# A change to a kernel

A Trainium2 kernel in raw Bass. Each change is traced through the code before it is run; then its result is given, and at the end why.

## The inputs

From the reference program:

~~~python
kernel_name = 'mk_adj_ffn_d1_adj_r2_2ec9cd'
~~~

The reference program's inputs, by name, type and shape:

~~~text
x: float32 [4096, 128]
adj: int32 [4096, 4096]
L0_gnn_inlayer2: float32 [4096, 128]
L0_gnn_W: float32 [128, 128]
L0_gnn_b: float32 [128]
L0_gnn_w1: float32 [128]
L0_gnn_b1: float32 [1]
L0_gnn_w2: float32 [128]
L0_gnn_b2: float32 [1]
L0_ffn_gate_w: float32 [128, 8]
L0_ffn_gate_b: float32 [8]
L0_ffn_W1: float32 [8, 128, 256]
L0_ffn_b1: float32 [8, 256]
L0_ffn_W2: float32 [8, 256, 128]
L0_ffn_b2: float32 [8, 128]
~~~

## The kernel

This version passes the check below. Parts that the changes do not touch are left out, as marked.

~~~python
from contextlib import ExitStack
import concourse.bass as bass
from concourse import mybir
P = 128
ALU = mybir.AluOpType
ACT = mybir.ActivationFunctionType
F32 = mybir.dt.float32
F16 = mybir.dt.float16
U8 = mybir.dt.uint8
U32 = mybir.dt.uint32
I32 = mybir.dt.int32
AX_X = mybir.AxisListType.X
# ... lines 13 to 16 left out
X_SCALE = 1024.0
W_SCALE = 256.0
C_SCALE = 64.0
def gnn_moe_kernel(nc, x, adj, in2, gnn_w, gnn_b, gnn_w1, gnn_b1, gnn_w2, gnn_b2,
                   gate_w, gate_b, W1, b1, W2, b2, out):
    N, D = x.shape
    E, _, H = W1.shape
    NK = N // P
    ST = 512
    NS = N // ST
    TS = ST // P
    Q = 4
    QJ = N // Q
    NB = QJ // P
    PR = 64
    NP = ST // PR
    PS_ = PR // 32
    SLOTS = 4
    CR = 4
    FC = H // P
    LAG = 3
    assert D == P and NS % 2 == 0 and E % 4 == 0 and FC == 2 and NP == 2 * SLOTS
    with ExitStack() as ctx:
        def sb(name, shape, dt=F32):
            return ctx.enter_context(nc.sbuf_tensor(name, shape, dt))
        def sem(name):
            return ctx.enter_context(nc.semaphore(name))
        bank = ctx.enter_context(nc.psum_tensor("bank", [P, 8, 512], F32))
        stage = sb("stage", [P, SLOTS, PS_, QJ], I32)
        maskT = sb("maskT", [P, 2, ST // 32, NB, 32, 4], U8)
        mask = sb("mask", [P, 2, PS_, QJ], U8)
        g_row = sb("g_row", [P, N])
        Y = sb("Y", [P, NK, D])
        x2 = sb("x2", [P, NK, D])
        share1 = sb("share1", [P, N])
# ... lines 52 to 54 left out
        w1h = sb("w1h", [P, E, H], F16)
        w1l = sb("w1l", [P, E, H], F16)
        w2h = sb("w2h", [P, E * FC, D], F16)
# ... lines 58 to 64 stand in the diff
        x_j = share3[:, :].rearrange("p (k d) -> p k d", d=D)
        w1raw = share3[:, 0:E * H].rearrange("p (e f) -> p e f", e=E)
        w2raw = share3[:, E * H:2 * E * H].rearrange("p (c d) -> p c d", d=D)
        ones = sb("ones", [P, P])
        ident = sb("ident", [P, P])
        ident16 = sb("ident16", [P, P], F16)
        back = sb("back", [P, D + 2])
        W_sb = sb("W_sb", [P, D])
        w_col = sb("w_col", [P, 2])
        b_col = sb("b_col", [P, 1])
        b_rep = sb("b_rep", [P, P])
        gb12 = sb("gb12", [P, 2])
        c12 = sb("c12", [P, 2])
        G = sb("G", [P, 2])
        g1_rep = sb("g1_rep", [P, P])
        f_sb = sb("f_sb", [P, NK, 2])
        nf2 = sb("nf2", [P, NK])
        part_max = sb("part_max", [P, 3])
        all_max = sb("all_max", [P, 3])
        tmp = sb("tmp", [P, 8])
        bias_g = sb("bias_g", [P, 1])
# ... lines 86 to 91 stand in the diff
        ru = sb("ru", [P, NK])
        st1 = sb("st1", [P, NK, 6])
        mv1 = sb("mv1", [P, NK, 2])
        sd1 = sb("sd1", [P, NK])
        rs1 = sb("rs1", [P, NK])
        all_rows = sb("all_rows", [P, D + 1])
        oT = sb("oT", [P, ST])
        fin = sb("fin", [P, TS, D + 1])
        empty = sb("empty", [P, TS])
        rinv = sb("rinv", [P, TS])
        st2 = sb("st2", [P, TS, 6])
        mv2 = sb("mv2", [P, TS, 2])
        sd2 = sb("sd2", [P, TS])
        rs2 = sb("rs2", [P, TS])
        xn2 = sb("xn2", [P, TS, D])
        xs = sb("xs", [P, TS, D])
        diff = sb("diff", [P, TS])
        gate_sb = sb("gate_sb", [P, E])
        gateb_sb = sb("gateb_sb", [P, E])
        order = sb("order", [P, E])
        b1_sb = sb("b1_sb", [E * FC, P])
        b1T = sb("b1T", [P, E * FC])
        b2_sb = sb("b2_sb", [2 * E, D])
        b2h = sb("b2h", [2 * E, D], F16)
        b2l = sb("b2l", [2 * E, D], F16)
        sel = sb("sel", [2 * E, E, P], F16)
        stage32 = stage[:].rearrange("p a b c -> p (a b c)").bitcast(F32)
        h = stage32[:, 0:2 * FC * ST].rearrange("p (r f t) -> p r f t", r=2, f=FC)
        hw = stage32[:, 2 * FC * ST:4 * FC * ST].rearrange("p (r f t) -> p r f t", r=2, f=FC)
        at32 = maskT[:].rearrange("p a b c d e -> p (a b c d e)").bitcast(F32)
# ... lines 122 to 140 stand in the diff
        adj_in = [sem(f"adj_in{i}") for i in range(SLOTS)]
        pool_const = sem("pool_const")
        pool_step = sem("pool_step")
# ... lines 144 to 149 stand in the diff
        f_ready = sem("f_ready")
        f_copied = sem("f_copied")
        pmax_ready = sem("pmax_ready")
        amax_ready = sem("amax_ready")
        bias_ready = sem("bias_ready")
        f1row_ready = sem("f1row_ready")
        grow_ready = sem("grow_ready")
        ru_exp = sem("ru_exp")
# ... lines 158 to 166 stand in the diff
        dve_step = sem("dve_step")
        conv_done = sem("conv_done")
        turned = sem("turned")
        c_ready = sem("c_ready")
        c_used = sem("c_used")
        oT_copied = sem("oT_copied")
        n_ready = sem("n_ready")
        post_step = sem("post_step")
        mv2_ready = sem("mv2_ready")
# ... lines 176 to 185 stand in the diff
        cwt_ready = sem("cwt_ready")
        cwt_copied = sem("cwt_copied")
        h_ready = sem("h_ready")
        gelu_done = sem("gelu_done")
        web_ready = sem("web_ready")
        hw_done = sem("hw_done")
# ... lines 192 to 198 left out
        def need(eng, s, v):
            if not (isinstance(v, int) and v <= 0):
                eng.wait_ge(s, v)
        def by_chunk(t):
            return t.rearrange("(q b a e) d -> q a b e d", q=Q, b=NB, a=32, e=4)
# ... lines 204 to 215 stand in the diff
                need(sp, conv_done, s * NP + p - SLOTS + 1)
                for q in range(Q):
# ... lines 218 to 228 stand in the diff
                sp.wait_ge(out_added, st + 1)
                sp.dma_start(out_v[st], out_sb).then_inc(out_free, 16)
            sp.wait_ge(out_free, 16 * NS + 1)
        @block.gpsimd
        def _(pool):
            pool.memset(ident[:], 0.0).then_inc(pool_step, 1)
            pool.memset(sel[:], 0.0).then_inc(pool_step, 1)
# ... lines 236 to 238 left out
            pool.wait_ge(pool_step, 2)
            pool.affine_select(out=ident[:], in_=ident[:], compare_op=ALU.not_equal, fill=1.0, base=0,
                               pattern=[[-1, P]], channel_multiplier=1).then_inc(pool_step, 1)
            pool.affine_select(out=sel[:], in_=sel[:], compare_op=ALU.not_equal, fill=1.0, base=0,
                               pattern=[[-1, E], [0, P]], channel_multiplier=1).then_inc(pool_step, 1)
            pool.wait_ge(pool_step, 4)
            pool.affine_select(out=sel[:], in_=sel[:], compare_op=ALU.not_equal, fill=1.0, base=-E,
                               pattern=[[-1, E], [0, P]], channel_multiplier=1).then_inc(pool_step, 1)
# ... lines 247 to 249 left out
            pool.tensor_copy(back[:, D:D + 1], ident[:, D - 1:D]).then_inc(pool_step, 1)
            pool.wait_ge(pool_step, 6)
# ... lines 252 to 271 stand in the diff
                     (w_col[:, 1:2], gnn_w2.rearrange("(p a) -> p a", a=1)),
                     (b_col[:], gnn_b.rearrange("(p a) -> p a", a=1)),
                     (gb12[:, 0:1], gnn_b1.rearrange("(p a) -> p a", a=1).partition_broadcast(P)),
                     (gb12[:, 1:2], gnn_b2.rearrange("(p a) -> p a", a=1).partition_broadcast(P)),
# ... lines 276 to 291 stand in the diff
            act.activation(u_col[:], f_sb[:, :, 1], ACT.Exp, bias=bias_u[:]).then_inc(ru_exp, 1)
# ... lines 293 to 311 stand in the diff
            def post_b(s):
# ... lines 313 to 351 stand in the diff
                act.wait_ge(hw_done, j + 1)
                need(act, ffn2_done, j + 1 - HR)
                act.activation(hh[:, e % HR], hw[:, e % 2], ACT.Copy).then_inc(hh_done, 1)
            def copy_y(st):
                act.wait_ge(ffn2_done, (st + 1) * E)
# ... lines 357 to 368 stand in the diff
            copy_y(NS - 1)
        @block.vector
        def _(dve):
            steps = [0, 0]
            def link(ins):
                steps[0] += 1
                ins.then_inc(dve_step, 1)
                dve.wait_ge(dve_step, steps[0])
            dve.memset(ones[:], 1.0)
# ... lines 378 to 407 stand in the diff
            link(tt(tmp[:, 0:1], c12[:, 0:1], c12[:, 1:2], ALU.add))
            tt(tmp[:, 1:2], tmp[:, 0:1], F2, ALU.add)
            link(tt(tmp[:, 2:3], F2, NF2, ALU.add))
            link(tt(tmp[:, 3:4], tmp[:, 1:2], F1, ALU.add))
            link(tt(tmp[:, 4:5], tmp[:, 3:4], tmp[:, 2:3], ALU.max))
            link(dve.tensor_scalar(tmp[:, 5:6], tmp[:, 4:5], STEEP, None, ALU.mult))
# ... lines 414 to 425 stand in the diff
            def turn(s, p, par):
# ... lines 427 to 432 stand in the diff
                def post_link(ins):
                    n[0] += 1
# ... lines 435 to 447 stand in the diff
                for t in range(TS):
                    xt = x2[:, bass.ds(s * TS + t, 1), :].rearrange("p a d -> p (a d)")
                    ins = dve.scalar_tensor_tensor(xs[:, t], fin[:, t, 0:D], rinv[:, t:t + 1], xt, ALU.mult, ALU.add)
# ... lines 451 to 457 stand in the diff
                link_(dve.tensor_tensor(mv2[:, :, 1], st2[:, :, 2], st2[:, :, 5], ALU.add))
                dve.tensor_scalar(mv2[:, :, 0], mv2[:, :, 0], 0.5, None, ALU.mult)
                link_(dve.scalar_tensor_tensor(diff[:], diff[:], 0.25, diff[:], ALU.mult, ALU.mult))
# ... lines 461 to 485 stand in the diff
                        dve.wait_ge(turned, (s + 1) * NP)
                    if first and k == 0:
                        dve.wait_ge(grow_ready, NB)
                    need(dve, c_used, s * NK + k - CR + 1)
                    dve.scalar_tensor_tensor(
                        c[:, k % CR].rearrange("p (s i) -> p s i", i=32),
                        g_row[:, bass.ds(s * ST, ST)].rearrange("p (s i) -> p s i", i=32), r_col[:, k:k + 1],
# ... lines 493 to 549 stand in the diff
                need(dve, ffn2_done, j + 1 - HR)
                dve.tensor_tensor(hl[:, e % HR], hw[:, e % 2], hh[:, e % HR], ALU.subtract).then_inc(hl_done, 1)
# ... lines 552 to 558 stand in the diff
                    weigh(st * E + e, e)
                    if e or not first:
# ... lines 561 to 566 stand in the diff
                experts(st)
            low(NS * E - 1, E - 1)
            add_out(NS - 1)
        @block.tensor
# ... lines 571 to 650 stand in the diff
                    need(pe, y_copied, st)
                pe.wait_ge(hl_done, j + 1)
                for f in range(FC):
# ... lines 654 to 656 left out
                    ins = mm(dst, wl, hh[:, r, f], start=False, stop=(e == E - 1 and f == FC - 1))
                ins.then_inc(ffn2_done, 1)
                if e == 0:
                    cols = bass.ds(st * ST, ST)
                    mm(dst, b2h[:], cwT[:, cols], start=False, stop=False)
                    mm(dst, b2l[:], cwT[:, cols], start=False, stop=False)
# ... lines 663 to 679 stand in the diff
            for e in range(E - LAG, E):
                ffn2((NS - 1) * E + e, e, NS - 1)
# ... lines 682 to 698 left out
~~~

## The check

Each version is built for the chip and then run in the instruction-level simulator with its race detector on. The run must end, and the outputs must be finite and agree with the reference within bounds. A version can fail by a data race, a semaphore race, a deadlock, NaN or inf, wrong values, a read of memory that it has not written, or a refusal by the build. The simulator fills memory that was never written with NaN and refuses most reads of bytes that still belong to an earlier tile.

## Change 1, to the kernel above

~~~diff
--- before.py
+++ after.py
@@ -58,7 +58,6 @@
         w2l = sb("w2l", [P, E * FC, D], F16)
         in2_j = share1[:, :].rearrange("p (k d) -> p k d", d=D)
         xin = in2_j
-        xnT = share1[:, :]
         in2T = share2[:, :]
         xh = share2[:, 0:N // 2].bitcast(F16)
         xl = share2[:, N // 2:N].bitcast(F16)
@@ -86,6 +85,9 @@
         bias_r = sb("bias_r", [P, 1])
         bias_u = sb("bias_u", [P, 1])
         eps = sb("eps", [P, 1])
+        nmr = sb("nmr", [P, TS])
+        gate_h = sb("gate_h", [P, E], F16)
+        gate_l = sb("gate_l", [P, E], F16)
         sig_bias = sb("sig_bias", [P, 1])
         r_col = sb("r_col", [P, NK])
         u_col = sb("u_col", [P, NK])
@@ -122,19 +124,20 @@
         HR = 4
         hh = at32[:, 0:HR * FC * ST // 2].bitcast(F16).rearrange("p (r f t) -> p r f t", r=HR, f=FC)
         hl = at32[:, HR * FC * ST // 2:HR * FC * ST].bitcast(F16).rearrange("p (r f t) -> p r f t", r=HR, f=FC)
-        gr = g_row[:, :]
+        gr = share1[:, :]
         lg = gr[:, 0:256].rearrange("p (n e) -> p n e", e=E)
         pr = gr[:, 256:512].rearrange("p (n e) -> p n e", e=E)
         code = gr[:, 512:768].rearrange("p (n e) -> p n e", e=E)
         sel1 = gr[:, 768:1024].rearrange("p (n e) -> p n e", e=E)
         sel2 = gr[:, 1024:1280].rearrange("p (n e) -> p n e", e=E)
         rowv = gr[:, 1280:1280 + 4 * NK].rearrange("p (v n) -> p v n", v=4)
-        cwT = gr[0:2 * E, 1536:1536 + N // 2].bitcast(F16)
-        cw16 = gr[:, 3584:3584 + NK * E].bitcast(F16).rearrange("p (n e) -> p n e", e=2 * E)
+        cwT = gr[0:2 * E, 1664:1664 + N // 2].bitcast(F16)
+        cw16 = gr[:, 1408:1408 + NK * E].bitcast(F16).rearrange("p (n e) -> p n e", e=2 * E)
         y_sb = c[:, 0, :]
         out_sb = c[:, 1, :].rearrange("p (t d) -> p t d", d=D)
         small_in = sem("small_in")
-        in2_in = sem("in2_in")
+        late_in = sem("late_in")
+        in2_in = [sem(f"in2_in{i}") for i in range(2)]
         xj_in = sem("xj_in")
         xn_in = sem("xn_in")
         w_in = sem("w_in")
@@ -144,6 +147,8 @@
         dve_const = sem("dve_const")
         brep_done = sem("brep_done")
         gc_done = sem("gc_done")
+        gate_split = sem("gate_split")
+        b2_split = sem("b2_split")
         g_copied = sem("g_copied")
         in2t_ready = sem("in2t_ready")
         in2t_copied = sem("in2t_copied")
@@ -158,9 +163,13 @@
         mv1_ready = sem("mv1_ready")
         sd1_ready = sem("sd1_ready")
         rs1_ready = sem("rs1_ready")
+        xc_step = sem("xc_step")
+        xc_done = sem("xc_done")
+        xin_made = sem("xin_made")
         xin_sum = sem("xin_sum")
         S_ready = sem("S_ready")
         y_rows = sem("y_rows")
+        w_step = sem("w_step")
         wsplit = sem("wsplit")
         b1_ready = sem("b1_ready")
         b1_copied = sem("b1_copied")
@@ -176,10 +185,15 @@
         sd2_ready = sem("sd2_ready")
         xn2_ready = sem("xn2_ready")
         xt_ready = sem("xt_ready")
-        xt_copied = sem("xt_copied")
+        x2_kept = sem("x2_kept")
+        nmr_ready = sem("nmr_ready")
+        lgp_ready = sem("lgp_ready")
+        lg_kept = sem("lg_kept")
         xh_ready = sem("xh_ready")
         xl_ready = sem("xl_ready")
-        lg_ready = sem("lg_ready")
+        z_ready = sem("z_ready")
+        rz_ready = sem("rz_ready")
+        route_step = sem("route_step")
         lgd_ready = sem("lgd_ready")
         pr_ready = sem("pr_ready")
         cw_ready = sem("cw_ready")
@@ -204,12 +218,18 @@
         adj_v = adj.rearrange("(t s i) (q j) -> t q i s j", s=PS_, i=32, q=Q)
         out_v = out.rearrange("(n t p) d -> n p t d", t=TS, p=P)
         dst_k = lambda t, q: t[32 * q:32 * q + 32].rearrange("a (b e) d -> a b (e d)", e=4)
-        NSMALL = 13
+        sums = bank[:, 5:8:2, :].rearrange("p b (t c) -> p b t c", c=256)
+        TURN = (2, 6)
+        ROUTE = ((0, NK - 2 * TS, 0), (NK - 2 * TS, NK, 1))
+        BA = (0, 2, 3)
         block = ctx.enter_context(nc.Block())
         @block.sync
         def _(sp):
-            for q in range(Q):
-                sp.dma_start(dst_k(in2_j, q), by_chunk(in2)[q].rearrange("a b e d -> a b (e d)")).then_inc(in2_in, 16)
+            half = NB // 2
+            for b in (0, half):
+                for q in range(Q):
+                    sp.dma_start(dst_k(in2_j, q)[:, b:b + half],
+                                 by_chunk(in2)[q].rearrange("a b e d -> a b (e d)")[:, b:b + half]).then_inc(in2_in[b // half], 16)
             for q in range(Q):
                 sp.dma_start(dst_k(x_j, q), by_chunk(x)[q].rearrange("a b e d -> a b (e d)")).then_inc(xj_in, 16)
             def load_adj(s, p):
@@ -218,11 +238,14 @@
                     sp.dma_start(stage[32 * q:32 * q + 32, p % SLOTS], adj_v[s * NP + p, q]).then_inc(adj_in[p % SLOTS], 16)
             for p in range(NP):
                 load_adj(0, p)
+            sp.dma_start(x2[:], x.rearrange("(n p) d -> p n d", p=P)).then_inc(xn_in, 16)
+            for p in range(NP):
+                load_adj(1, p)
             sp.wait_ge(y_rows, 1)
-            sp.wait_ge(xin_sum, 1)
+            sp.wait_ge(xin_made, 1)
             sp.dma_start(w1raw, W1.rearrange("e d f -> d e f")).then_inc(w_in, 16)
             sp.dma_start(w2raw, W2.rearrange("e (c f) d -> f (e c) d", c=FC)).then_inc(w_in, 16)
-            with sp.Fori(1, NS) as s:
+            with sp.Fori(2, NS) as s:
                 for p in range(NP):
                     load_adj(s, p)
             with sp.Fori(0, NS) as st:
@@ -252,20 +275,24 @@
             pool.drain().then_inc(pool_const, 1)
             pool.wait_ge(pmax_ready, 1)
             pool.partition_all_reduce(all_max[:], part_max[:], P, RMAX).then_inc(amax_ready, 1)
-            pool.wait_ge(rs1_ready, 1)
+            pool.wait_ge(xc_done, 1)
             pool.wait_ge(in2t_ready, NK // 4)
-            for k in range(NK):
-                ins = pool.tensor_scalar(xin[:, k], x_j[:, k], mv1[:, k, 0:1], rs1[:, k:k + 1],
-                                         ALU.subtract, ALU.mult)
-            ins.then_inc(pool_step, 1)
-            pool.wait_ge(pool_step, 7)
-            n, steps = NK // 2, 7
+            pool.tensor_tensor(xin, x_j, rs1[:].unsqueeze(2).to_broadcast([P, NK, D]), ALU.mult).then_inc(xin_made, 1)
+            pool.wait_ge(xin_made, 1)
+            n, steps = NK // 2, 6
             while n:
                 pool.tensor_tensor(xin[:, 0:n], xin[:, 0:n], xin[:, n:2 * n], ALU.add).then_inc(pool_step, 1)
                 steps += 1
                 pool.wait_ge(pool_step, steps)
                 n //= 2
             pool.drain().then_inc(xin_sum, 1)
+            pool.wait_ge(w_in, 32)
+            for n, (raw, hi, lo) in enumerate(((w1raw, w1h[:], w1l[:]), (w2raw, w2h[:], w2l[:]))):
+                pool.tensor_scalar(raw, raw, W_SCALE, None, ALU.mult).then_inc(w_step, 1)
+                pool.wait_ge(w_step, 2 * n + 1)
+                pool.tensor_copy(hi, raw).then_inc(w_step, 1)
+                pool.wait_ge(w_step, 2 * n + 2)
+                pool.tensor_tensor(lo, raw, hi, ALU.subtract).then_inc(wsplit, 1)
         @block.scalar
         def _(act):
             small = [(W_sb[:], gnn_w), (w_col[:, 0:1], gnn_w1.rearrange("(p a) -> p a", a=1)),
@@ -276,16 +303,22 @@
                      (gate_sb[:], gate_w), (gateb_sb[:], gate_b.rearrange("(a e) -> a e", a=1).partition_broadcast(P)),
                      (b1_sb[:], b1.rearrange("e (c f) -> (e c) f", c=FC)),
                      (b2_sb[0:E], b2), (b2_sb[E:2 * E], b2)]
-            for dst, src in small:
+            for n, (dst, src) in enumerate(small):
                 if len(src.shape) == 3:
                     src = src.rearrange("p a e -> p (a e)")
-                act.dma_start(dst, src).then_inc(small_in, 16)
-            act.dma_start(x2[:], x.rearrange("(n p) d -> p n d", p=P)).then_inc(xn_in, 16)
+                act.dma_start(dst, src).then_inc(small_in if n < 4 else late_in, 16)
+            def convert(s, p):
+                act.wait_ge(adj_in[p % SLOTS], 64 * (s * 2 + p // SLOTS + 1))
+                need(act, turned, s * NP + p - 1)
+                act.activation(mask[:, p % 2], stage[:, p % SLOTS], ACT.Sigmoid, bias=sig_bias[:],
+                               scale=1000.0).then_inc(conv_done, 1)
             for b in range(NB):
                 act.wait_ge(in2t_ready, b + 1)
-                act.activation(in2T[:, 512 * b:512 * b + 512], bank[:, 6 + b % 2, :], ACT.Copy).then_inc(in2t_copied, 1)
+                act.activation(in2T[:, 512 * b:512 * b + 512], bank[:, TURN[b % 2], :], ACT.Copy).then_inc(in2t_copied, 1)
+            act.wait_ge(dve_const, 1)
+            convert(0, 0)
+            convert(0, 1)
             act.wait_ge(mv1_ready, 1)
-            act.wait_ge(dve_const, 1)
             act.activation(sd1[:], mv1[:, :, 1], ACT.Sqrt, bias=eps[:]).then_inc(sd1_ready, 1)
             act.wait_ge(bias_ready, 1)
             act.activation(r_col[:], f_sb[:, :, 1], ACT.Exp, bias=bias_r[:], scale=-STEEP).then_inc(ru_exp, 1)
@@ -293,19 +326,10 @@
             g_nat = g_row[:, :].rearrange("p (q b a e) -> p b q a e", q=Q, b=NB, a=32, e=4)
             for b in range(NB):
                 act.wait_ge(f1row_ready, b + 1)
-                act.activation(g_nat[:, b], bank[:, 6 + b % 2, :].rearrange("p (e q a) -> p q a e", e=4, q=Q),
+                act.activation(g_nat[:, b], bank[:, TURN[b % 2], :].rearrange("p (e q a) -> p q a e", e=4, q=Q),
                                ACT.Exp, bias=bias_g[:], scale=STEEP).then_inc(grow_ready, 1)
             act.wait_ge(b1_ready, 1)
-            act.activation(b1T[:], bank[:, 4, 0:E * FC], ACT.Copy).then_inc(b1_copied, 1)
-            def convert(s, p):
-                act.wait_ge(adj_in[p % SLOTS], 64 * (s * 2 + p // SLOTS + 1))
-                need(act, turned, s * NP + p - 1)
-                act.activation(mask[:, p % 2], stage[:, p % SLOTS], ACT.Sigmoid, bias=sig_bias[:],
-                               scale=1000.0).then_inc(conv_done, 1)
-            def copy_oT(s):
-                act.wait_ge(c_used, (s + 1) * NK)
-                need(act, n_ready, s)
-                return act
+            act.activation(b1T[:], bank[:, 3, 0:E * FC], ACT.Copy).then_inc(b1_copied, 1)
             def post_a(s, par):
                 act.wait_ge(c_used, s * NK + NK)
                 act.activation(oT[:], bank[:, par, :], ACT.Copy).then_inc(oT_copied, 1)
@@ -313,39 +337,53 @@
                 act.wait_ge(mv2_ready, s + 1)
                 act.activation(sd2[:], mv2[:, :, 1], ACT.Sqrt, bias=eps[:]).then_inc(sd2_ready, 1)
             def post_c(s):
+                act.wait_ge(nmr_ready, s + 1)
+                for t in range(TS):
+                    ins = act.activation(xn2[:, t], xs[:, t], ACT.Identity, bias=nmr[:, t:t + 1], scale=rs2[:, t:t + 1])
+                ins.then_inc(xn2_ready, 1)
+                act.activation(x2[:, bass.ds(s * TS, TS), :], xs[:], ACT.Copy).then_inc(x2_kept, 1)
+            def post_d(s):
                 act.wait_ge(xt_ready, s + 1)
-                act.activation(xnT[:, bass.ds(s * ST, ST)], bank[:, 4, :], ACT.Copy).then_inc(xt_copied, 1)
+                act.activation(xh[:, bass.ds(s * ST, ST)], bank[:, 5, :], ACT.Copy, scale=X_SCALE).then_inc(xh_ready, 1)
+            def route_exp(n0, n1, r):
+                act.wait_ge(lgd_ready, r + 1)
+                act.activation(pr[:, n0:n1], lg[:, n0:n1], ACT.Exp).then_inc(pr_ready, 1)
+            def route_copy(n0, n1, r):
+                for n in range(n0, n1, 8):
+                    m = min(8, n1 - n)
+                    src = bank[0:2 * E, 7 if r else BA[n // 8], 0:m * P // 2].bitcast(F16)
+                    act.wait_ge(cwt_ready, n // 8 + 1)
+                    act.activation(cwT[:, P * n:P * (n + m)], src, ACT.Copy).then_inc(cwt_copied, 1)
             def supertile(s, par, first=False, last=False):
                 if not first:
                     post_a(s - 1, 1 - par)
                 for p in range(NP):
                     if not last:
                         convert(s + 1, p)
+                    if last and p == 0:
+                        route_exp(*ROUTE[0])
+                    if p == 2 and not first:
+                        post_b(s - 1)
                     if p == 3 and not first:
-                        post_b(s - 1)
-                    if p == 6 and not first:
                         post_c(s - 1)
-            for p in range(NP):
+                    if p == 5 and not first:
+                        post_d(s - 1)
+            act.wait_ge(conv_done, 5)
+            for p in range(5, NP):
                 convert(0, p)
             supertile(0, 0, first=True)
             with act.Fori(0, NS // 2 - 1) as i:
                 supertile(i * 2 + 1, 1)
                 supertile(i * 2 + 2, 0)
             supertile(NS - 1, 1, last=True)
+            route_copy(*ROUTE[0])
             post_a(NS - 1, 1)
-            post_b(NS - 1)
-            post_c(NS - 1)
-            act.wait_ge(lgd_ready, 1)
-            act.activation(pr, lg, ACT.Exp).then_inc(pr_ready, 1)
-            for n in range(4):
-                act.wait_ge(cwt_ready, n + 1)
-                act.activation(cwT[:, 1024 * n:1024 * n + 1024], bank[0:2 * E, n, :].bitcast(F16), ACT.Copy).then_inc(cwt_copied, 1)
             def gelu(j, e):
                 for f in range(FC):
                     act.wait_ge(h_ready, FC * j + f + 1)
                     if f == 0:
                         need(act, hw_done, j - 1)
-                    act.activation(h[:, e % 2, f], bank[:, 2 * (e % 2) + f, :], ACT.Gelu,
+                    act.activation(h[:, e % 2, f], bank[:, 2 * ((e + 1) % 2) + f, :], ACT.Gelu,
                                    bias=b1T[:, FC * e + f:FC * e + f + 1],
                                    scale=1.0 / (X_SCALE * W_SCALE)).then_inc(gelu_done, 1)
             def high(j, e):
@@ -357,12 +395,20 @@
                 act.activation(y_sb, bank[:, 6, :], ACT.Copy, scale=1.0 / (C_SCALE * W_SCALE)).then_inc(y_copied, 1)
             def experts(st, first=False):
                 for e in range(E):
+                    if e == LAG and not first:
+                        copy_y(st - 1)
                     gelu(st * E + e, e)
                     if e or not first:
                         high(st * E + e - 1, (e - 1) % E)
-                    if e == LAG and not first:
-                        copy_y(st - 1)
+                    if first and e == 2:
+                        post_b(NS - 1)
+                        post_c(NS - 1)
+                    if first and e == 4:
+                        post_d(NS - 1)
+                    if first and e == 6:
+                        route_exp(*ROUTE[1])
             experts(0, first=True)
+            route_copy(*ROUTE[1])
             with act.Fori(1, NS) as st:
                 experts(st)
             high(NS * E - 1, E - 1)
@@ -378,30 +424,30 @@
             dve.memset(sig_bias[:], -500.0)
             link(dve.memset(eps[:], LN_EPS))
             dve.drain().then_inc(dve_const, 1)
-            dve.wait_ge(small_in, 16 * 11)
+            dve.wait_ge(small_in, 64)
             dve.tensor_scalar(b_rep[:], ones[:], b_col[:], None, ALU.mult).then_inc(brep_done, 1)
+            dve.wait_ge(gc_done, 1)
+            dve.wait_ge(late_in, 16 * 7)
+            link(dve.tensor_copy(G[:], bank[:, 4, 0:2]))
+            dve.tensor_tensor(c12[:], bank[:, 4, 2:4], gb12[:], ALU.add)
+            link(dve.tensor_scalar(g1_rep[:], ones[:], G[:, 0:1], None, ALU.mult))
+            dve.drain().then_inc(g_copied, 1)
             dve.wait_ge(xj_in, 64)
-            for k in range(NK):
+            for k in range(NK // 2):
+                dve.bn_stats(st1[:, k], x_j[:, k])
+            dve.wait_ge(f_ready, 1)
+            dve.tensor_copy(f_sb[:], bank[:, 4, 0:2 * NK].rearrange("p (k c) -> p k c", c=2)).then_inc(f_copied, 1)
+            dve.wait_ge(f_copied, 1)
+            link(dve.tensor_scalar(nf2[:], f_sb[:, :, 1], -1.0, None, ALU.mult))
+            dve.tensor_reduce(part_max[:, 0:1], f_sb[:, :, 0], AX_X, ALU.max)
+            dve.tensor_reduce(part_max[:, 1:2], f_sb[:, :, 1], AX_X, ALU.max)
+            dve.tensor_reduce(part_max[:, 2:3], nf2[:], AX_X, ALU.max).then_inc(pmax_ready, 1)
+            for k in range(NK // 2, NK):
                 ins = dve.bn_stats(st1[:, k], x_j[:, k])
             link(ins)
             for k in range(NK):
                 ins = dve.bn_aggr(mv1[:, k], st1[:, k])
             ins.then_inc(mv1_ready, 1)
-            dve.wait_ge(gc_done, 1)
-            link(dve.tensor_copy(G[:], bank[:, 5, 0:2]))
-            dve.tensor_tensor(c12[:], bank[:, 5, 2:4], gb12[:], ALU.add)
-            link(dve.tensor_scalar(g1_rep[:], ones[:], G[:, 0:1], None, ALU.mult))
-            dve.drain().then_inc(g_copied, 1)
-            dve.wait_ge(sd1_ready, 1)
-            dve.reciprocal(rs1[:], sd1[:]).then_inc(rs1_ready, 1)
-            dve.wait_ge(rs1_ready, 1)
-            dve.wait_ge(f_ready, 1)
-            dve.tensor_copy(f_sb[:], bank[:, 5, 0:2 * NK].rearrange("p (k c) -> p k c", c=2)).then_inc(f_copied, 1)
-            dve.wait_ge(f_copied, 1)
-            link(dve.tensor_scalar(nf2[:], f_sb[:, :, 1], -1.0, None, ALU.mult))
-            dve.tensor_reduce(part_max[:, 0:1], f_sb[:, :, 0], AX_X, ALU.max)
-            dve.tensor_reduce(part_max[:, 1:2], f_sb[:, :, 1], AX_X, ALU.max)
-            dve.tensor_reduce(part_max[:, 2:3], nf2[:], AX_X, ALU.max).then_inc(pmax_ready, 1)
             dve.wait_ge(amax_ready, 1)
             F1, F2, NF2 = all_max[:, 0:1], all_max[:, 1:2], all_max[:, 2:3]
             tt = lambda o, a, b, op: dve.tensor_tensor(o, a, b, op)
@@ -414,12 +460,6 @@
             dve.scalar_tensor_tensor(bias_g[:], tmp[:, 1:2], STEEP, tmp[:, 5:6], ALU.mult, ALU.subtract)
             dve.scalar_tensor_tensor(bias_r[:], F2, STEEP, tmp[:, 5:6], ALU.mult, ALU.subtract)
             dve.tensor_scalar(bias_u[:], F2, -1.0, None, ALU.mult).then_inc(bias_ready, 1)
-            dve.wait_ge(ru_exp, 2)
-            link(tt(ru[:], rs1[:], u_col[:], ALU.mult))
-            for k in range(NK):
-                ins = dve.tensor_scalar(Y[:, k], x_j[:, k], mv1[:, k, 0:1], ru[:, k:k + 1], ALU.subtract, ALU.mult)
-            link(ins)
-            dve.tensor_copy(Y[:, :, D - 1], u_col[:]).then_inc(y_rows, 1)
             at = maskT[:].rearrange("p r s b i e -> p r s b e i")
             at32v = maskT[:].rearrange("p r s b i e -> p r s (b i e)").bitcast(U32)
             mask32 = mask[:].rearrange("p r s j -> p r (s j)").bitcast(U32)
@@ -427,6 +467,30 @@
                 dve.wait_ge(conv_done, s * NP + p + 1)
                 dve.transpose(at32v[:, par, PS_ * p:PS_ * p + PS_, :].rearrange("p s w -> p (s w)"),
                               mask32[:, p % 2]).then_inc(turned, 1)
+            def convert(p):
+                dve.wait_ge(adj_in[p % SLOTS], 64 * (p // SLOTS + 1))
+                dve.wait_ge(turned, p - 1)
+                dve.wait_ge(conv_done, p)
+                dve.tensor_scalar(mask[:, p % 2], stage[:, p % SLOTS], 0.0, None, ALU.is_gt).then_inc(conv_done, 1)
+            wide = lambda t: t.unsqueeze(2).to_broadcast([P, NK, D])
+            turn(0, 0, 0)
+            turn(0, 1, 0)
+            convert(2)
+            turn(0, 2, 0)
+            dve.tensor_tensor(x_j, x_j, wide(mv1[:, :, 0]), ALU.subtract).then_inc(xc_step, 1)
+            dve.wait_ge(sd1_ready, 1)
+            link(dve.reciprocal(rs1[:], sd1[:]))
+            dve.wait_ge(xc_step, 1)
+            dve.drain().then_inc(xc_done, 1)
+            convert(3)
+            turn(0, 3, 0)
+            dve.wait_ge(ru_exp, 2)
+            link(dve.tensor_tensor(ru[:], rs1[:], u_col[:], ALU.mult))
+            link(dve.tensor_tensor(Y[:], x_j, wide(ru[:]), ALU.mult))
+            dve.tensor_copy(Y[:, :, D - 1], u_col[:]).then_inc(y_rows, 1)
+            convert(4)
+            for p in range(4, NP):
+                turn(0, p, 0)
             POST = 8
             def post_chain(s):
                 n = [0]
@@ -435,13 +499,13 @@
                     ins.then_inc(post_step, 1)
                     dve.wait_ge(post_step, s * POST + n[0])
                 return post_link
-            sums = bank[:, 2:4, :].rearrange("p b (t c) -> p (b t) c", c=256)
             def post_a(s):
                 link_ = post_chain(s)
                 dve.wait_ge(n_ready, s + 1)
-                link_(dve.tensor_scalar(empty[:], sums[:, :, D], 0.0, None, ALU.is_equal))
+                link_(dve.tensor_scalar(empty[:].rearrange("p (b t) -> p b t", b=2), sums[:, :, :, D], 0.0, None, ALU.is_equal))
                 for t in range(TS):
-                    ins = dve.scalar_tensor_tensor(fin[:, t], all_rows[:], empty[:, t:t + 1], sums[:, t, 0:D + 1],
+                    ins = dve.scalar_tensor_tensor(fin[:, t], all_rows[:], empty[:, t:t + 1],
+                                                   sums[:, t // 2, t % 2, 0:D + 1],
                                                    ALU.mult, ALU.add)
                 link_(ins)
                 link_(dve.reciprocal(rinv[:], fin[:, :, D]))
@@ -451,7 +515,6 @@
                 link_(ins)
                 for t in range(TS):
                     ins = dve.bn_stats(st2[:, t], xs[:, t])
-                dve.tensor_copy(x2[:, bass.ds(s * TS, TS), :], xs[:])
                 link_(ins)
                 dve.tensor_tensor(diff[:], st2[:, :, 1], st2[:, :, 4], ALU.subtract)
                 dve.tensor_tensor(mv2[:, :, 0], st2[:, :, 1], st2[:, :, 4], ALU.add)
@@ -461,25 +524,47 @@
                 dve.scalar_tensor_tensor(mv2[:, :, 1], mv2[:, :, 1], 1.0 / D, diff[:], ALU.mult,
                                          ALU.add).then_inc(mv2_ready, 1)
             def post_b(s):
+                link_ = post_chain(s)
                 dve.wait_ge(sd2_ready, s + 1)
                 dve.reciprocal(rs2[:], sd2[:]).then_inc(post_step, 1)
                 dve.wait_ge(post_step, s * POST + POST)
-                for t in range(TS):
-                    ins = dve.tensor_scalar(xn2[:, t], xs[:, t], mv2[:, t, 0:1], rs2[:, t:t + 1], ALU.subtract, ALU.mult)
-                ins.then_inc(xn2_ready, 1)
+                dve.scalar_tensor_tensor(nmr[:], mv2[:, :, 0], -1.0, rs2[:], ALU.mult, ALU.mult).then_inc(nmr_ready, 1)
             def post_c(s):
                 cols = bass.ds(s * ST, ST)
-                dve.wait_ge(xt_copied, s + 1)
-                dve.tensor_scalar(xh[:, cols], xnT[:, cols], X_SCALE, None, ALU.mult).then_inc(xh_ready, 1)
                 dve.wait_ge(xh_ready, s + 1)
-                dve.scalar_tensor_tensor(xl[:, cols], xnT[:, cols], X_SCALE, xh[:, cols], ALU.mult,
+                dve.scalar_tensor_tensor(xl[:, cols], bank[:, 5, :], X_SCALE, xh[:, cols], ALU.mult,
                                          ALU.subtract).then_inc(xl_ready, 1)
-            def split_weights():
-                dve.wait_ge(w_in, 32)
-                for raw, hi, lo in ((w1raw, w1h[:], w1l[:]), (w2raw, w2h[:], w2l[:]), (b2_sb[:], b2h[:], b2l[:])):
-                    link(dve.tensor_scalar(hi, raw, W_SCALE, None, ALU.mult))
-                    ins = dve.scalar_tensor_tensor(lo, raw, W_SCALE, hi, ALU.mult, ALU.subtract)
-                ins.then_inc(wsplit, 1)
+            def post_d(s):
+                dve.wait_ge(lgp_ready, s + 1)
+                dve.scalar_tensor_tensor(lg[:, bass.ds(s * TS, TS), :], bank[:, 7, 0:TS * E].rearrange("p (t e) -> p t e", e=E),
+                                         1.0 / (X_SCALE * W_SCALE), gateb_sb[:].unsqueeze(1).to_broadcast([P, TS, E]),
+                                         ALU.mult, ALU.add).then_inc(lg_kept, 1)
+            def route_a(n0, n1, r):
+                dve.wait_ge(lg_kept, NS - 2 * (1 - r))
+                L = lg[:, n0:n1, :]
+                link(dve.tensor_reduce(rowv[:, 0, n0:n1], L, AX_X, ALU.max))
+                tt(L, L, rowv[:, 0, n0:n1].unsqueeze(2).to_broadcast([P, n1 - n0, E]), ALU.subtract).then_inc(lgd_ready, 1)
+            def route_b(n0, n1, r):
+                L, Pr, code_, s1, s2 = (t[:, n0:n1, :] for t in (lg, pr, code, sel1, sel2))
+                row = lambda v: rowv[:, v, n0:n1]
+                tok = lambda v: row(v).unsqueeze(2).to_broadcast([P, n1 - n0, E])
+                dve.wait_ge(pr_ready, r + 1)
+                dve.tensor_reduce(row(1), Pr, AX_X, ALU.add)
+                link(dve.tensor_reduce(row(2), Pr, AX_X, ALU.max))
+                for chosen, t in ((s1, Pr), (s2, L)):
+                    link(tt(code_, t, tok(2), ALU.is_equal))
+                    link(tt(code_, code_, order[:].unsqueeze(1).to_broadcast([P, n1 - n0, E]), ALU.mult))
+                    link(dve.tensor_reduce(row(3), code_, AX_X, ALU.max))
+                    link(tt(chosen, code_, tok(3), ALU.is_equal))
+                    if chosen is s1:
+                        link(dve.scalar_tensor_tensor(L, s1, -2.0, Pr, ALU.mult, ALU.add))
+                        link(dve.tensor_reduce(row(2), L, AX_X, ALU.max))
+                link(tt(s1, s1, s2, ALU.add))
+                dve.reciprocal(row(0), row(1))
+                link(tt(Pr, Pr, s1, ALU.mult))
+                link(dve.scalar_tensor_tensor(Pr, Pr, C_SCALE, tok(0), ALU.mult, ALU.mult))
+                link(dve.tensor_copy(cw16[:, n0:n1, 0:E], Pr))
+                tt(cw16[:, n0:n1, E:2 * E], Pr, cw16[:, n0:n1, 0:E], ALU.subtract).then_inc(cw_ready, 1)
             def supertile(s, par, first=False, last=False):
                 for k in range(NK):
                     if k == 0:
@@ -493,57 +578,40 @@
                         at[:, par, :, k // 4, k % 4, :], ALU.max, ALU.mult).then_inc(c_ready, 1)
                     if k % 4 == 3 and not last:
                         turn(s + 1, k // 4, 1 - par)
-                    if not first and k == 12:
+                    if not first and k == 8:
                         post_a(s - 1)
-                    if not first and k == 20:
+                    if not first and k == 14:
                         post_b(s - 1)
-                    if not first and k == 29:
+                    if not first and k == 23:
                         post_c(s - 1)
+                    if not first and k == 30:
+                        post_d(s - 1)
                     if first and k == 16:
+                        dve.wait_ge(late_in, 16 * 7)
+                        link(dve.tensor_scalar(gate_h[:], gate_sb[:], W_SCALE, None, ALU.mult))
+                        dve.scalar_tensor_tensor(gate_l[:], gate_sb[:], W_SCALE, gate_h[:], ALU.mult,
+                                                 ALU.subtract).then_inc(gate_split, 1)
+                        link(dve.tensor_scalar(b2h[:], b2_sb[:], W_SCALE, None, ALU.mult))
+                        dve.scalar_tensor_tensor(b2l[:], b2_sb[:], W_SCALE, b2h[:], ALU.mult,
+                                                 ALU.subtract).then_inc(b2_split, 1)
+                    if last and k == 3:
+                        route_a(*ROUTE[0])
+                    if last and k == 11:
+                        route_b(*ROUTE[0])
+                    if first and k == NK - 1:
+                        dve.wait_ge(S_ready, 1)
                         dve.wait_ge(xn_in, 16)
-                        split_weights()
-                        dve.wait_ge(S_ready, 1)
-                        dve.tensor_copy(all_rows[:, 0:D], bank[:, 5, 0:D]).then_inc(dve_step, 1)
-                        steps[0] += 1
-            for p in range(NP):
-                turn(0, p, 0)
+                        link(dve.tensor_copy(all_rows[:, 0:D], bank[:, 3, 0:D]))
             supertile(0, 0, first=True)
-            dve.wait_ge(dve_step, steps[0])
             with dve.Fori(0, NS // 2 - 1) as i:
                 supertile(i * 2 + 1, 1)
                 supertile(i * 2 + 2, 0)
             supertile(NS - 1, 1, last=True)
-            post_a(NS - 1)
-            post_b(NS - 1)
-            post_c(NS - 1)
-            tok = lambda v: rowv[:, v, :].unsqueeze(2).to_broadcast([P, NK, E])
-            over = lambda t: t.unsqueeze(1).to_broadcast([P, NK, E])
-            dve.wait_ge(lg_ready, 1)
-            link(tt(lg, bank[:, 5, 0:NK * E].rearrange("p (n e) -> p n e", e=E), over(gateb_sb[:]), ALU.add))
-            link(dve.tensor_reduce(rowv[:, 0], lg, AX_X, ALU.max))
-            tt(lg, lg, tok(0), ALU.subtract).then_inc(lgd_ready, 1)
-            dve.wait_ge(pr_ready, 1)
-            dve.tensor_reduce(rowv[:, 1], pr, AX_X, ALU.add)
-            link(dve.tensor_reduce(rowv[:, 2], pr, AX_X, ALU.max))
-            for chosen in (sel1, sel2):
-                link(tt(code, pr if chosen is sel1 else lg, tok(2), ALU.is_equal))
-                link(tt(code, code, over(order[:]), ALU.mult))
-                link(dve.tensor_reduce(rowv[:, 3], code, AX_X, ALU.max))
-                link(tt(chosen, code, tok(3), ALU.is_equal))
-                if chosen is sel1:
-                    link(dve.scalar_tensor_tensor(lg, sel1, -2.0, pr, ALU.mult, ALU.add))
-                    link(dve.tensor_reduce(rowv[:, 2], lg, AX_X, ALU.max))
-            link(tt(sel1, sel1, sel2, ALU.add))
-            link(dve.reciprocal(rowv[:, 0], rowv[:, 1]))
-            link(tt(pr, pr, sel1, ALU.mult))
-            link(dve.scalar_tensor_tensor(pr, pr, C_SCALE, tok(0), ALU.mult, ALU.mult))
-            link(dve.tensor_copy(cw16[:, :, 0:E], pr))
-            tt(cw16[:, :, E:2 * E], pr, cw16[:, :, 0:E], ALU.subtract).then_inc(cw_ready, 1)
             def weigh(j, e):
                 dve.wait_ge(gelu_done, FC * (j + 1))
                 dve.wait_ge(web_ready, j + 1)
                 need(dve, hl_done, j - 1)
-                dve.tensor_tensor(hw[:, e % 2], h[:, e % 2], bank[:, 4 + e % 2, :].unsqueeze(1).to_broadcast([P, FC, ST]),
+                dve.tensor_tensor(hw[:, e % 2], h[:, e % 2], bank[:, 4, :].unsqueeze(1).to_broadcast([P, FC, ST]),
                                   ALU.mult).then_inc(hw_done, 1)
             def low(j, e):
                 dve.wait_ge(hh_done, j + 1)
@@ -552,7 +620,7 @@
             def add_out(st):
                 dve.wait_ge(yt_ready, st + 1)
                 dve.wait_ge(out_free, st * 16 + 1)
-                dve.tensor_tensor(out_sb, bank[:, 7, :].rearrange("p (t d) -> p t d", d=D),
+                dve.tensor_tensor(out_sb, bank[:, 5, :].rearrange("p (t d) -> p t d", d=D),
                                   x2[:, bass.ds(st * TS, TS), :], ALU.add).then_inc(out_added, 1)
             def experts(st, first=False):
                 for e in range(E):
@@ -561,6 +629,18 @@
                         low(st * E + e - 1, (e - 1) % E)
                     if e == LAG + 1 and not first:
                         add_out(st - 1)
+                    if first and e == 1:
+                        post_a(NS - 1)
+                    if first and e == 2:
+                        post_b(NS - 1)
+                    if first and e == 4:
+                        post_c(NS - 1)
+                    if first and e == 5:
+                        post_d(NS - 1)
+                    if first and e == 6:
+                        route_a(*ROUTE[1])
+                    if first and e == 7:
+                        route_b(*ROUTE[1])
             dve.memset(eps[:], LN_EPS).then_inc(out_free, 1)
             experts(0, first=True)
             with dve.Fori(1, NS) as st:
@@ -571,80 +651,89 @@
         def _(pe):
             mm = pe.matmul
             pe.wait_ge(brep_done, 1)
-            mm(bank[:, 5, 0:2], W_sb[:], w_col[:], start=True, stop=True)
-            mm(bank[:, 5, 2:4], b_rep[:], w_col[:], start=True, stop=True).then_inc(gc_done, 1)
+            mm(bank[:, 4, 0:2], W_sb[:], w_col[:], start=True, stop=True)
+            mm(bank[:, 4, 2:4], b_rep[:], w_col[:], start=True, stop=True).then_inc(gc_done, 1)
             pe.wait_ge(pool_const, 1)
-            pe.wait_ge(in2_in, 64)
             for b in range(NB):
+                pe.wait_ge(in2_in[b // (NB // 2)], 64)
                 need(pe, in2t_copied, b - 1)
                 for e in range(4):
-                    ins = pe.transpose(bank[:, 6 + b % 2, P * e:P * e + P], in2_j[:, 4 * b + e], ident[:])
+                    ins = pe.transpose(bank[:, TURN[b % 2], P * e:P * e + P], in2_j[:, 4 * b + e], ident[:])
                 ins.then_inc(in2t_ready, 1)
-            pe.transpose(bank[:, 4, 0:E * FC], b1_sb[:], ident[0:E * FC, 0:E * FC]).then_inc(b1_ready, 1)
+            pe.wait_ge(late_in, 16 * 7)
+            pe.transpose(bank[:, 3, 0:E * FC], b1_sb[:], ident[0:E * FC, 0:E * FC]).then_inc(b1_ready, 1)
             pe.wait_ge(in2t_copied, NB)
             pe.wait_ge(g_copied, 1)
             for k in range(NK):
-                ins = mm(bank[:, 5, 2 * k:2 * k + 2], in2T[:, P * k:P * k + P], G[:], start=True, stop=True)
+                ins = mm(bank[:, 4, 2 * k:2 * k + 2], in2T[:, P * k:P * k + P], G[:], start=True, stop=True)
             ins.then_inc(f_ready, 1)
             for b in range(NB):
                 need(pe, grow_ready, b - 1)
-                mm(bank[:, 6 + b % 2, :], g1_rep[:], in2T[:, 512 * b:512 * b + 512], start=True, stop=True).then_inc(f1row_ready, 1)
-            sums = bank[:, 2:4, :].rearrange("p b (t c) -> p (b t) c", c=256)
+                mm(bank[:, TURN[b % 2], :], g1_rep[:], in2T[:, 512 * b:512 * b + 512], start=True, stop=True).then_inc(f1row_ready, 1)
             def post_a(s):
                 pe.wait_ge(oT_copied, s + 1)
                 for t in range(TS):
-                    ins = mm(sums[:, t, 0:D + 1], oT[:, P * t:P * t + P], back[:, 0:D + 1], start=True, stop=True)
+                    ins = mm(sums[:, t // 2, t % 2, 0:D + 1], oT[:, P * t:P * t + P], back[:, 0:D + 1], start=True, stop=True)
                 ins.then_inc(n_ready, 1)
             def post_b(s):
                 pe.wait_ge(xn2_ready, s + 1)
                 for t in range(TS):
-                    ins = pe.transpose(bank[:, 4, P * t:P * t + P], xn2[:, t], ident[:])
+                    ins = pe.transpose(bank[:, 5, P * t:P * t + P], xn2[:, t], ident[:])
                 ins.then_inc(xt_ready, 1)
-            def supertile(s, par, first=False):
+            def post_c(s):
+                pe.wait_ge(xl_ready, s + 1)
+                for t in range(TS):
+                    toks = bass.ds(s * ST + P * t, P)
+                    dst = bank[:, 7, E * t:E * t + E]
+                    mm(dst, xh[:, toks], gate_h[:], start=True, stop=False)
+                    mm(dst, xl[:, toks], gate_h[:], start=False, stop=False)
+                    ins = mm(dst, xh[:, toks], gate_l[:], start=False, stop=True)
+                ins.then_inc(lgp_ready, 1)
+            def route(n0, n1, r):
+                pe.wait_ge(cw_ready, r + 1)
+                for n in range(n0, n1, 8):
+                    m = min(8, n1 - n)
+                    dst = bank[0:2 * E, 7 if r else BA[n // 8], :].bitcast(F16)
+                    for t in range(m):
+                        ins = pe.transpose(dst[:, P * t:P * t + P], cw16[:, n + t], ident16[:])
+                    ins.then_inc(cwt_ready, 1)
+            def supertile(s, par, first=False, last=False):
                 for k in range(NK):
                     pe.wait_ge(c_ready, s * NK + k + 1)
                     mm(bank[:, par, :], Y[:, k], c[:, k % CR], start=(k == 0), stop=(k == NK - 1)).then_inc(c_used, 1)
-                    if first and k == 8:
+                    if first and k == NK - 3:
                         pe.wait_ge(xin_sum, 1)
-                        pe.wait_ge(f_copied, 1)
-                        mm(bank[:, 5, 0:D], ones[:], xin[:, 0], start=True, stop=True).then_inc(S_ready, 1)
-                    if not first and k == 6:
+                        pe.wait_ge(gate_split, 1)
+                        mm(bank[:, 3, 0:D], ones[:], xin[:, 0], start=True, stop=True).then_inc(S_ready, 1)
+                    if not first and k == 5:
                         post_a(s - 1)
-                    if not first and k == 26:
+                    if not first and k == 18:
                         post_b(s - 1)
+                    if not first and k == 25:
+                        post_c(s - 1)
+                    if last and k == 28:
+                        route(*ROUTE[0])
             pe.wait_ge(y_rows, 1)
             pe.wait_ge(b1_copied, 1)
             supertile(0, 0, first=True)
             with pe.Fori(0, NS // 2 - 1) as i:
                 supertile(i * 2 + 1, 1)
                 supertile(i * 2 + 2, 0)
-            supertile(NS - 1, 1)
-            post_a(NS - 1)
-            post_b(NS - 1)
-            pe.wait_ge(xt_copied, NS)
-            for n in range(NK):
-                ins = mm(bank[:, 5, E * n:E * n + E], xnT[:, P * n:P * n + P], gate_sb[:], start=True, stop=True)
-            ins.then_inc(lg_ready, 1)
-            pe.wait_ge(cw_ready, 1)
-            for n in range(4):
-                dst = bank[0:2 * E, n, :].bitcast(F16)
-                for t in range(8):
-                    ins = pe.transpose(dst[:, P * t:P * t + P], cw16[:, 8 * n + t], ident16[:])
-                ins.then_inc(cwt_ready, 1)
-            pe.wait_ge(cwt_copied, 4)
-            pe.wait_ge(xl_ready, NS)
-            pe.wait_ge(wsplit, 1)
+            supertile(NS - 1, 1, last=True)
+            pe.wait_ge(cwt_copied, len(BA))
+            pe.wait_ge(wsplit, 2)
+            pe.wait_ge(b2_split, 1)
             def ffn1(j, e, st):
                 cols = bass.ds(st * ST, ST)
-                need(pe, hw_done, j - 1)
                 need(pe, gelu_done, FC * (j - 1))
                 for f in range(FC):
                     wh, wl = w1h[:, e, P * f:P * f + P], w1l[:, e, P * f:P * f + P]
-                    dst = bank[:, 2 * (e % 2) + f, :]
+                    dst = bank[:, 2 * ((e + 1) % 2) + f, :]
                     mm(dst, wh, xh[:, cols], start=True, stop=False)
                     mm(dst, wh, xl[:, cols], start=False, stop=False)
                     mm(dst, wl, xh[:, cols], start=False, stop=True).then_inc(h_ready, 1)
-                mm(bank[:, 4 + e % 2, :], sel[:, e], cwT[:, cols], start=True, stop=True).then_inc(web_ready, 1)
+            def spread(j, e, st):
+                mm(bank[:, 4, :], sel[:, e], cwT[:, bass.ds(st * ST, ST)], start=True, stop=True).then_inc(web_ready, 1)
             def ffn2(j, e, st):
                 dst = bank[:, 6, :]
                 if e == 0:
@@ -663,17 +752,28 @@
             def turn_y(st):
                 pe.wait_ge(y_copied, st + 1)
                 for t in range(TS):
-                    ins = pe.transpose(bank[:, 7, P * t:P * t + P], y_sb[:, P * t:P * t + P], ident[:])
+                    ins = pe.transpose(bank[:, 5, P * t:P * t + P], y_sb[:, P * t:P * t + P], ident[:])
                 ins.then_inc(yt_ready, 1)
             def experts(st, first=False):
                 for e in range(E):
                     ffn1(st * E + e, e, st)
+                    need(pe, hw_done, st * E + e)
                     if e >= LAG:
                         ffn2(st * E + e - LAG, e - LAG, st)
                     elif not first:
                         ffn2(st * E + e - LAG, e - LAG + E, st - 1)
                     if e == LAG and not first:
                         turn_y(st - 1)
+                    spread(st * E + e, e, st)
+                    if first and e == 0:
+                        post_a(NS - 1)
+                    if first and e == 3:
+                        post_b(NS - 1)
+                    if first and e == 4:
+                        post_c(NS - 1)
+                    if first and e == E - 1:
+                        route(*ROUTE[1])
+                        pe.wait_ge(cwt_copied, len(BA) + 1)
             experts(0, first=True)
             with pe.Fori(1, NS) as st:
                 experts(st)
~~~

### Trace

1. Hunks in order.
- `xnT` goes; `nmr`, `gate_h`, `gate_l` are added.
- `gr` moves from `g_row` to `share1`; `cwT` sits at 1664 and `cw16` at 1408.
- Semaphores: `in2_in` is split in two, `late_in` is split from `small_in`, and many are new.
- `sums` takes banks 5 and 7; `TURN`, `ROUTE`, `BA` are new.
- SP: `in2` in halves, `x2` load, `load_adj(1, p)` before the weights, `Fori(2, NS)`.
- Pool: wide `xin` and the weight split.
- ACT: early converts, LN apply, `xh` from PSUM, routing in two parts.
- DVE: reordered prologue, `convert`, gate split, `post_d`, `route_a`/`route_b`.
- PE: new banks, gate matmuls in `post_c`, `route`, `spread`; the last post moves into `experts(0)`.

2. Sizes. The old layout (256-wide `lg`, `NK*E`) gives E=8, NK=32, N=4096, NS=8, TS=4, NB=8, NP=8. In `gr`: `rowv` 1280–1408, `cw16` 1408–1664, `cwT` 1664–3712 of 4096, with no overlap. SBUF: large tensors are about 188 KiB if `c` and the shares have the sizes their uses imply, and small ones about 18200 B, so about 210700 B against about 212,800. The three new tensors add 48 B.

3. Can `lg` in `share1` meet live `xin`? `xin[:, 0]` is last read by PE's `S_ready` matmul. DVE waits `S_ready` at k=31 of supertile 0, and `post_d(0)` first writes `lg` in supertile 1. The `in2_j` reads end earlier: Pool waits `in2t_ready` 8 before overwriting. Closed.

4. DMA counts. `small` has 11 entries: 4 on `small_in` (64) and 7 on `late_in` (112). Each `in2_in` half has 4 DMAs, 64. All waits ask for the full total, as the Trainium skill's DMA page demands. `x2` arrives under `xn_in`, waited at k=31 before the first `post_a`.

5. Does `conv_done`, now raised by ACT and DVE, make a semaphore race? ACT raises 1 and 2. DVE's `convert(2)` waits `conv_done` 2, then raises 3, 4, 5. ACT waits 5, then raises 6 to 8. The handovers are ordered. The mask slot: `convert(p)` waits `turned` p-1, so turn p-2 is finished. The slot semaphore for p=4 is 64*2=128, issued after `conv_done` 1. Closed.

6. Does the prologue deadlock? DVE needs `f_ready`: PE needs `in2t_copied` 8 (ACT, before its converts) and `g_copied` (DVE, earlier). ACT's sqrt needs `mv1_ready`, raised before DVE's first `turn`. DVE's `ru_exp` 2 needs `bias_ready`, also earlier. ACT's wait for 5 needs DVE `convert(4)`, which comes after Y and needs nothing later from ACT. SP's `load_adj(1, 7)` needs `conv_done` 12, reached inside supertile 0, which needs no weights. No cycle.

7. `x_j`: DVE centres it in place (`xc_step`), drains into `xc_done`, and Pool then reads it with `rs1`. The weight DMA into `share3` waits `y_rows` and `xin_made`, covering both readers. Pool step counts: start 6, then one per halving. `w_step` is 1, 2, then 3, 4, matching `2*n+1` and `2*n+2`; `wsplit` reaches 2, which PE awaits. Pool touches only SBUF.

8. Supertile s, middle trip. PE `post_a` k=5, DVE `post_a` k=8, `post_b` k=14 after ACT p=2, ACT `post_c` p=3, PE `post_b` k=18, ACT `post_d` p=5, DVE `post_c` k=23, PE `post_c` k=25, DVE `post_d` k=30. ACT `convert` p=3 needs turn 1 (k=7), p=4 turn 2 (k=11), p=5 turn 3 (k=15). DVE's turn 5 at k=23 needs convert 5, issued before `post_d`. No circular wait.

9. Banks 5 and 7. Sums are read by DVE, then `nmr_ready`, `xn2_ready` let PE overwrite bank 5. DVE reads bank 5 only after ACT's `xh_ready`; PE's gate matmuls wait `xl_ready`. The next sums write bank 7 after `lg_kept`, with no direct wait: DVE's k=31 `c_ready` follows `post_d` on DVE's FIFO, and the Vector page says an op starts only once the pipe is empty. PE has waited on that. Each three-matmul gate group finishes before the next `start=True`, which clears bits and not data, per the PSUM page. Closed.

10. `x2_kept` is awaited by nobody. `xs` is rewritten by DVE after `n_ready`, which follows `oT_copied`, a later ACT instruction. `xn2` reuse follows ACT's own `xt_ready` wait. `add_out` reads `x2` much later than other ACT increments. `POST` still counts 8: the removed copy carried no link.

11. Routing part 0. `lg_kept` 6 covers tiles 0–23. DVE `route_a` k=3, ACT exp p=0, DVE `route_b` k=11, PE `route` k=28 into banks 0, 2, 3. Bank 0 belonged to s=6 and `oT_copied` 7 was seen; supertile 7 accumulates in bank 1; banks 2 and 3 lost their readers with `grow_ready` and the `all_rows` copy. Eight f16 transposes fill 1024 slots. `cwt_copied` 3 frees them before `ffn1`. The unlinked `reciprocal(row(0), row(1))` is followed by a linked op before use.

12. `experts(0)`. e=0: `h` in banks 2/3, `spread` in 4, PE `post_a(7)` waits `oT_copied` 8, so bank 1 is free for e=1. DVE `post_a` e=1, ACT `post_b`/`post_c` and DVE `post_b` e=2, PE `post_b` e=3, ACT `post_d`, DVE `post_c`, PE `post_c` e=4, DVE `post_d` e=5, routing e=6–7, PE `route(1)` in bank 7 e=7. At e=4 DVE's `low(3)` needs ACT `high(3)`, which stands before `post_d`. ACT's `route_copy` waits `cwt_ready` 4 after `experts(0)`; PE waits `cwt_copied` 4. Every wait meets an earlier increment.

13. Does `dve.memset(eps[:], LN_EPS)` race with the moved ACT `post_b(7)`? The earlier read gave `sd2_ready` 7, which DVE awaited; the later read waits `mv2_ready` 8, after the memset on DVE. Ordered.

14. Steady experts. Bank 4 is single, but `spread(j)` follows `need(pe, hw_done, st * E + e)`, so weigh j-1 has read it. `h` banks are guarded by `gelu_done` 2(j-1), and ACT and PE agree on `(e + 1) % 2`. `copy_y` at e=3 needs the `ffn2` issued by e=2. `turn_y` and `add_out` share bank 5, ordered through later `hw_done`.

15. Values: `nmr` is -mean·rs; logits divide by X_SCALE·W_SCALE; three f16 products keep about 22 bits; `is_gt` 0 equals the sigmoid for 0/1 adjacency. The strided slice `5:8:2` is plain step indexing.

16. Nothing found fails on the printed lines. The riskiest access is the sums write into bank 7 over the logits, closed by k=31's `c_ready` following `post_d`. The forecast is a pass.

Verdict before the run: it passes the check (chance of passing: 80 in 100).

### Result

The version passed the check.

## Why change 1 passed

A near version failed with a semaphore race:

~~~text
SemaphoreRace: PE (I-2113) waits for semaphore $102 in2_in >= 64, which can be met by SP (I-52) (incremented it to 16), SP (I-53) (incremented it to 32), SP (I-54) (incremented it to 48), SP (I-55) (incremented it to 64) and also by SP (I-56) (incremented it to 80), SP (I-57) (incremented it to 96), SP (I-58) (incremented it to 112), SP (I-59) (incremented it to 128): on hardware the wait may pass after either.
~~~

From that version to this one (the hunks that bear on the fault; 3 others are left out):

~~~diff
--- before.py
+++ after.py
@@ -138,5 +138,5 @@
         small_in = sem("small_in")
         late_in = sem("late_in")
-        in2_in = sem("in2_in")
+        in2_in = [sem(f"in2_in{i}") for i in range(2)]
         xj_in = sem("xj_in")
         xn_in = sem("xn_in")
@@ -230,5 +230,5 @@
                 for q in range(Q):
                     sp.dma_start(dst_k(in2_j, q)[:, b:b + half],
-                                 by_chunk(in2)[q].rearrange("a b e d -> a b (e d)")[:, b:b + half]).then_inc(in2_in, 16)
+                                 by_chunk(in2)[q].rearrange("a b e d -> a b (e d)")[:, b:b + half]).then_inc(in2_in[b // half], 16)
             for q in range(Q):
                 sp.dma_start(dst_k(x_j, q), by_chunk(x)[q].rearrange("a b e d -> a b (e d)")).then_inc(xj_in, 16)
@@ -656,5 +656,5 @@
             pe.wait_ge(pool_const, 1)
             for b in range(NB):
-                pe.wait_ge(in2_in, 64 * (1 + b // (NB // 2)))
+                pe.wait_ge(in2_in[b // (NB // 2)], 64)
                 need(pe, in2t_copied, b - 1)
                 for e in range(4):
~~~

The near version broke at the new two-half load of `in2`, which lets PE start transposing after the first half. In the near version all eight DMAs raise one semaphore, and PE waits `64 * (1 + b // (NB // 2))`. The message says the wait for 64 can be met by SP I-52 to I-55 and also by I-56 to I-59, which are in flight together. Intermediate counts therefore say nothing about which half landed, and the Trainium skill's DMA page gives the same rule: two DMAs in flight that share a semaphore can fill each other's count.

This version closes it with `in2_in = [sem(f"in2_in{i}") for i in range(2)]`, `.then_inc(in2_in[b // half], 16)` on the load and `pe.wait_ge(in2_in[b // (NB // 2)], 64)`. Each half has four DMAs of 16, so 64 is the full total of its own semaphore and no other increment can meet it. `late_in` (7 × 16 = 112) and `small_in` (4 × 16 = 64) follow the same pattern.

The near version's three other hunks are not printed here; the message names only `in2_in`, and their effect alone is not run.

On a chip. No chip run of this version is shown, and a pass in the simulator leaves that open.

The trace in hindsight. The forecast was right. Step 4 decided it: four DMAs per `in2_in` half and a wait for the full 64. It did not say that one shared semaphore would fail.

Step 9 is false in "an op starts only once the pipe is empty": the Vector page adds that a next op that is not held starts earlier. What orders bank 7 is the completion increment of the k=31 `c_ready`, behind `post_d` in the Vector engine's strict FIFO, which PE has waited on.

Step 2's space total rested on left-out declarations of `c`, `share2` and `share3`; the accepted build settles that it fits. The run settles the checker's side of steps 5, 6, 8 and 12: no semaphore race on `conv_done` and no deadlock.

To carry over. When one load is split so that a consumer can start on the first part while the others are in flight, and no wait stands between the issues of the parts, check that each part's DMAs raise a semaphore of their own and that each wait asks for that semaphore's full total.
